# A change to a kernel

A Trainium2 kernel in raw Bass. Each change is traced through the code before it is run; then its result is given, and at the end why.

## The inputs

From the reference program:

~~~python
kernel_name = 'mk_macaron_d1_jaxref_r8_f661d2'
_drawn_inputs = setup_inputs
def setup_inputs(seed: int=0):
    np.random.seed(seed)
    _w = jnp.asarray
    def _L0_attn_setup():
        import jax, jax.numpy as jnp
        import numpy as np
        W_SEG = 256
        R = 4
        H = 16
        key = jax.random.key(seed)
        k0, k1, k2 = jax.random.split(key, 3)
        B, S, Hid = (2, 1024, 128)
        X = jax.random.normal(k0, (B, S, Hid), dtype=jnp.float32)
        Wq = jax.random.normal(k1, (Hid, Hid), dtype=jnp.float32) * 0.02
        bq = jnp.zeros((Hid,), jnp.float32)
        Wkv = jax.random.normal(k2, (Hid, 2 * Hid), dtype=jnp.float32) * 0.02
        bkv = jnp.zeros((2 * Hid,), jnp.float32)
        return {'X': X, 'Wq': Wq, 'bq': bq, 'Wkv': Wkv, 'bkv': bkv}
    _L0_attn_in = _L0_attn_setup()
    def _L0_ffn_setup():
        import jax, jax.numpy as jnp
        import numpy as np
        B, S, D, H, E = (4, 256, 128, 512, 8)
        key = jax.random.key(seed)
        ks = jax.random.split(key, 8)
        s_d = 1.0 / np.sqrt(D)
        s_h = 1.0 / np.sqrt(H)
        return {'x': jax.random.normal(ks[0], (B, S, D), dtype=jnp.float32), 'gate_w': jax.random.uniform(ks[1], (E, D), jnp.float32, -s_d, s_d), 'gate_b': jax.random.uniform(ks[2], (E,), jnp.float32, -s_d, s_d), 'w1': jax.random.uniform(ks[3], (E, H, D), jnp.float32, -s_d, s_d), 'b1': jax.random.uniform(ks[4], (E, H), jnp.float32, -s_d, s_d), 'w2': jax.random.uniform(ks[5], (E, D, H), jnp.float32, -s_h, s_h), 'b2': jax.random.uniform(ks[6], (E, D), jnp.float32, -s_h, s_h)}
    _L0_ffn_in = _L0_ffn_setup()
    _d = {'L0_attn_X': _L0_attn_in['X'], 'L0_attn_Wq': _L0_attn_in['Wq'], 'L0_attn_bq': _L0_attn_in['bq'], 'L0_attn_Wkv': _L0_attn_in['Wkv'], 'L0_attn_bkv': _L0_attn_in['bkv'], 'L0_ffn_gate_w': _L0_ffn_in['gate_w'], 'L0_ffn_gate_b': _L0_ffn_in['gate_b'], 'L0_ffn_w1': _L0_ffn_in['w1'], 'L0_ffn_b1': _L0_ffn_in['b1'], 'L0_ffn_w2': _L0_ffn_in['w2'], 'L0_ffn_b2': _L0_ffn_in['b2']}
    _x0 = _d['L0_attn_X']
    _d['L0_attn_X'] = jax.random.normal(jax.random.fold_in(jax.random.key(seed), 1), (32, 256, 128), dtype=_x0.dtype)
    del _x0
    return _d
def setup_inputs(seed=0):
    import zlib
    import numpy as np
    out = dict(_drawn_inputs(seed))
    spreads = {'L0_attn_bq': (0.0, 0.8), 'L0_attn_bkv': (0.0, 0.1)}
    factors = {'L0_attn_Wq': 8.0, 'L0_attn_Wkv': 2.919}
    for name, (base, spread) in spreads.items():
        noise = np.random.default_rng([zlib.crc32(name.encode()), seed]).standard_normal(out[name].shape)
        drawn = base * np.exp(spread * noise) if base else spread * noise
        out[name] = jnp.asarray(drawn.astype(out[name].dtype))
    for name, factor in factors.items():
        out[name] = (out[name] * factor).astype(out[name].dtype)
    return out
~~~

## The kernel

This version passes the check below.

~~~python
from contextlib import ExitStack
import numpy as np
import concourse.bass as bass
from concourse import mybir
ALU = mybir.AluOpType
ACT = mybir.ActivationFunctionType
AX = mybir.AxisListType
F32 = mybir.dt.float32
BF16 = mybir.dt.bfloat16
I32 = mybir.dt.int32
U32 = mybir.dt.uint32
P = 128
HEADS, HEAD_DIM, R = 16, 8, 4
CLASS_HEADS = HEADS // R
CLASS_CH = CLASS_HEADS * HEAD_DIM
ROWS = CLASS_HEADS // 2
PAIR = 2 * (HEAD_DIM + 1)
C_IDENT, C_TRI, C_IOTA, C_LOWER, C_HEAD, C_END = 0, 128, 256, 264, 336, 340
def shape_constants(experts):
    c = np.zeros((P, C_END), np.float32)
    k = np.arange(P)
    c[:, C_IDENT:C_IDENT + P] = k[:, None] == k[None, :]
    c[:, C_TRI:C_TRI + P] = k[:, None] < k[None, :]
    e = np.arange(experts)
    c[:, C_IOTA:C_IOTA + experts] = e - experts
    c[:, C_LOWER:C_LOWER + (experts + 1) * experts] = (e[None, :] < np.arange(experts + 1)[:, None]).reshape(1, -1)
    c[:, C_HEAD:C_HEAD + CLASS_HEADS] = (k[:, None] % CLASS_CH) // HEAD_DIM == np.arange(CLASS_HEADS)[None, :]
    return c
def macaron_kernel(nc, x, w_qkv, b_qkv, gate_w, gate_b, w1, b1, w2, b2, consts, out):
    TOKENS, D = x.shape
    E = gate_w.shape[1]
    HID = w1.shape[2]
    HC = HID // P
    CHUNKS = TOKENS // (P * R)
    HEAD = 6
    TAIL = 4
    MAIN = CHUNKS - TAIL
    groups = {(0, 0): (0, HEAD, 0), (0, 1): (HEAD, CHUNKS - HEAD, 1), (1, 0): (0, MAIN, 1), (1, 1): (MAIN, TAIL, 0)}
    phases = list(groups)
    norms = {("ffn0", 0): HEAD, ("ffn0", HEAD): CHUNKS - HEAD, ("attn", 0): HEAD, ("attn", HEAD): MAIN - HEAD,
             ("ffn1", 0): HEAD, ("attn", MAIN): TAIL, ("ffn1", HEAD): MAIN - HEAD,
             ("ffn1", MAIN): TAIL // 2, ("ffn1", MAIN + TAIL // 2): TAIL - TAIL // 2}
    TG_MAX = max(chunks for _, chunks, _ in groups.values()) * R
    EARLY_QUADS = 2
    QUAD = 4
    SEQ = P // 2
    AHEAD = 2
    QUARTER = P // R
    LOGIT_BANKS, RANK_BANK = (4, 6, 3), 7
    GATE_BANKS = 2
    sizes = [[chunks * R for _, chunks, buffer in groups.values() if buffer == b] for b in range(2)]
    MIN_TILES = [min(n) for n in sizes]
    MAX_TILES = [max(n) + E for n in sizes]
    LOADED_TILES = [-(-(n + AHEAD) // QUAD) * QUAD for n in MAX_TILES]
    ROWS_CAP = [n * P for n in LOADED_TILES]
    EPS = 1e-5
    FILLS, SPARES = 4, 2
    FILL = [n * D // P // FILLS for n in ROWS_CAP]
    SCALE = float(1.0 / np.sqrt(HEAD_DIM))
    QKV = 3 * CLASS_CH
    sorted_in = [nc.dram_tensor(f"sorted_in{b}", (ROWS_CAP[b], D), F32, kind="Internal").ap() for b in range(2)]
    sorted_out = [nc.dram_tensor(f"sorted_out{b}", (MAX_TILES[b] * P, D), F32, kind="Internal").ap() for b in range(2)]
    x_chunks = x.rearrange("(c p r) d -> p c (r d)", p=P, r=R)
    out_chunks = out.rearrange("(c p r) d -> p c (r d)", p=P, r=R)
    with ExitStack() as ctx:
        def sb(name, shape, dt=F32):
            return ctx.enter_context(nc.sbuf_tensor(name, shape, dt))
        def sem(name):
            return ctx.enter_context(nc.semaphore(name))
        bank = [ctx.enter_context(nc.psum_tensor(f"bank{i}", [P, 512], F32)) for i in range(8)]
        cst = sb("cst", [P, C_END])
        ident = cst[:, C_IDENT:C_IDENT + P]
        expert_iota = cst[:, C_IOTA:C_IOTA + E]
        lower = cst[:, C_LOWER:C_LOWER + (E + 1) * E].rearrange("p (i e) -> p i e", e=E)
        head_mask = cst[:, C_HEAD:C_HEAD + CLASS_HEADS]
        tri = sb("tri", [P, P], BF16)
        ones = sb("ones", [P, P], BF16)
        w1_sb = sb("w1_sb", [P, E, HID])
        w2_sb = sb("w2_sb", [P, E, HC, D])
        b1_sb = sb("b1_sb", [P, E * HC])
        b2_sb = sb("b2_sb", [P, E, D])
        gate_sb = sb("gate_sb", [P, QUARTER])
        gate_b_sb = sb("gate_b_sb", [P, E])
        wqkv_sb = sb("wqkv_sb", [P, R, QKV])
        bqkv_sb = sb("bqkv_sb", [P, R, QKV])
        x_sb = sb("x_sb", [P, CHUNKS, R * D])
        xn_sb = sb("xn_sb", [P, CHUNKS, R, D])
        kinds = {"attn": "attn", "ffn0": "ffn", "ffn1": "ffn"}
        by_use = {name: {kind: sb(f"{name}_{kind}", shape) for kind in ("attn", "ffn")} for name, shape in
                  (("stats", [P, CHUNKS * R, 6]), ("mean", [P, CHUNKS * R]), ("rstd", [P, CHUNKS * R]),
                   ("offset", [P, CHUNKS * R]))}
        stats, mean, rstd, offset = ({use: by_use[name][kind] for use, kind in kinds.items()}
                                     for name in ("stats", "mean", "rstd", "offset"))
        var = sb("var", [P, TG_MAX])
        diff = sb("diff", [P, TG_MAX])
        m2 = sb("m2", [P, TG_MAX])
        std = sb("std", [P, TG_MAX])
        xnT = sb("xnT", [P, 2, R, P])
        logitsT = sb("logitsT", [P, 2, P])
        logits = sb("logits", [P, TG_MAX, E])
        top = sb("top", [P, TG_MAX])
        hit = sb("hit", [P, TG_MAX, E])
        first = sb("first", [P, TG_MAX])
        onehot = sb("onehot", [P, TG_MAX, E], BF16)
        place = sb("place", [P, TG_MAX, E])
        tiles_i = sb("tiles_i", [P, E], I32)
        starts_m = sb("starts_m", [P, E + 1, E])
        starts_f = sb("starts_f", [P, E + 1])
        starts = {k: sb(f"starts_{k[0]}{k[1]}", [P, E + 1], I32) for k in phases}
        rows_f = sb("rows_f", [P, TG_MAX])
        rows = {k: sb(f"rows_{k[0]}{k[1]}", [P, groups[k][1] * R], U32) for k in phases}
        zeros = sb("zeros", [P, max(FILL)])
        tiles = [sb(f"tiles{b}", [P, LOADED_TILES[b], D]) for b in range(2)]
        x_stage = sb("x_stage", [P, D])
        xT = sb("xT", [P, P])
        hT = sb("hT", [P, HC, P])
        V_SLOTS = 3
        qk = sb("qk", [P, 2, R, CLASS_CH])
        q_by_class = sb("q_by_class", [P, R, P])
        k_by_head = sb("k_by_head", [P, CLASS_HEADS, P])
        v_pairs = sb("v_pairs", [P, V_SLOTS, R, ROWS, 2, PAIR])
        row_max = sb("row_max", [P, R * CLASS_HEADS])
        probs = sb("probs", [P, 2, R, CLASS_HEADS * SEQ])
        probsT = sb("probsT", [P, R * ROWS, P])
        inv_sum = sb("inv_sum", [P, R * CLASS_HEADS])
        attended = sb("attended", [P, R * CLASS_HEADS, HEAD_DIM])
        consts_loaded, weights_loaded = sem("consts_loaded"), sem("weights_loaded")
        XL = 8
        x_loaded = [sem(f"x_loaded{i}") for i in range(XL)]
        experts_loaded, halved = sem("experts_loaded"), sem("halved")
        gate_cleared = sem("gate_cleared")
        zeros_ready = sem("zeros_ready")
        padded = [sem(f"padded{b}") for b in range(2)]
        spares_filled = sem("spares_filled")
        v_done = sem("v_done")
        blocks_cleared = sem("blocks_cleared")
        var_ready, std_ready = sem("var_ready"), sem("std_ready")
        rstd_ready = sem("rstd_ready")
        xn_ready = [sem(f"xn_ready{c}") for c in range(CHUNKS)]
        xnT_done, xnT_copied = sem("xnT_done"), sem("xnT_copied")
        logitsT_done, logitsT_copied = sem("logitsT_done"), sem("logitsT_copied")
        logits_done, onehot_ready, ranks_done = sem("logits_done"), sem("onehot_ready"), sem("ranks_done")
        routed = sem("routed")
        scattered = {k: sem(f"scattered_{k[0]}{k[1]}") for k in phases}
        tiles_loaded = {k: sem(f"tiles_loaded_{k[0]}{k[1]}") for k in phases}
        early_loaded = {k: sem(f"early_loaded_{k[0]}{k[1]}") for k in phases if k[1] == 1}
        x_staged = {k: sem(f"x_staged_{k[0]}{k[1]}") for k in phases}
        xT_done = {k: sem(f"xT_done_{k[0]}{k[1]}") for k in phases}
        xT_copied = {k: sem(f"xT_copied_{k[0]}{k[1]}") for k in phases}
        h_done = {k: sem(f"h_done_{k[0]}{k[1]}") for k in phases}
        relu_v = {k: sem(f"relu_v_{k[0]}{k[1]}") for k in phases}
        relu_a = {k: sem(f"relu_a_{k[0]}{k[1]}") for k in phases}
        y_done = {k: sem(f"y_done_{k[0]}{k[1]}") for k in phases}
        y_copied = {k: sem(f"y_copied_{k[0]}{k[1]}") for k in phases}
        y_stored = {k: sem(f"y_stored_{k[0]}{k[1]}") for k in phases}
        experts_done, pe_phases, v_phases = sem("experts_done"), sem("pe_phases"), sem("v_phases")
        gathered = [sem(f"gathered{c}") for c in range(CHUNKS)]
        ffn_added = [sem(f"ffn_added{c}") for c in range(CHUNKS)]
        qkv_done, qk_ready, v_ready = sem("qkv_done"), sem("qk_ready"), sem("v_ready")
        qT_done, q_ready, kT_done, k_ready = sem("qT_done"), sem("q_ready"), sem("kT_done"), sem("k_ready")
        scores_done, shifted, exp_done = sem("scores_done"), sem("shifted"), sem("exp_done")
        probsT_done, probsT_copied = sem("probsT_done"), sem("probsT_copied")
        ctx_done, ctx_used = sem("ctx_done"), sem("ctx_used")
        out_stored = sem("out_stored")
        block = ctx.enter_context(nc.Block())
        norm_phase = {step: i for i, step in enumerate(norms)}
        transposed = [("ffn0", 0, CHUNKS), ("attn", 0, MAIN), ("ffn1", 0, MAIN), ("attn", MAIN, TAIL),
                      ("ffn1", MAIN, TAIL)]
        norm_at = {step: i for i, step in enumerate(
            (use, at + j) for use, at, chunks in transposed for j in range(chunks))}
        batch_of = {(use, at + j): (use, at) for (use, at), chunks in norms.items() for j in range(chunks)}
        norm_round = {"ffn0": 1, "attn": 2, "ffn1": 3}
        deviations = {0: {HEAD - 4: [("attn", HEAD)], HEAD: [("ffn1", 0)], MAIN - 1: [("attn", MAIN)]},
                      MAIN: {TAIL // 2 + 1: [("ffn1", MAIN)]}}
        scaled_at_end = {0: {}, MAIN: {TAIL - 1: [("ffn1", MAIN + c) for c in range(TAIL // 2)]}}
        late_moments = {0: {}, MAIN: {}}
        for c in range(HEAD, MAIN):
            late_moments[0].setdefault(max(0, HEAD - 5 - (MAIN - 1 - c) // 2), []).append(c)
        for c in range(MAIN, CHUNKS):
            late_moments[0].setdefault(HEAD - 3 + c - MAIN, []).append(c)
        FIRST_MOMENTS, FIRST_NORM = 0, E // 2
        ACT_SCALED = {0: HEAD - 2, 2: HEAD - 1}
        POOL_SCALED = 5
        EARLY = (CHUNKS - HEAD) // 2
        def score_batches(k):
            tg = groups[k][1] * R
            return [slice(i, min(tg, i + 4 * R)) for i in range(0, tg, 4 * R)]
        onehot_base = {k: sum(len(score_batches(p)) for p in phases[:i]) for i, k in enumerate(phases)}
        logits_base = {k: sum(groups[p][1] for p in phases[:i]) for i, k in enumerate(phases)}
        route_phase = {k: i for i, k in enumerate(phases)}
        attention_runs = [(0, MAIN), (MAIN, TAIL)]
        def end_of(eng, k, e):
            eng.wait_ge(routed, route_phase[k] + 1)
            return eng.value_load(starts[k][0:1, e + 1:e + 2], min_val=e + 1, max_val=MAX_TILES[groups[k][2]])
        def expert_bounds(eng, k):
            return [0] + [end_of(eng, k, e) for e in range(E)]
        def expert_total(eng, k):
            return eng.value_load(starts[k][0:1, E:E + 1], min_val=E, max_val=MAX_TILES[groups[k][2]])
        def add_ffn(eng, f, c):
            eng.wait_ge(gathered[c], 16 * R * (f + 1))
            eng.tensor_tensor(x_sb[:, c, :], x_sb[:, c, :], xn_sb[:, c, :, :].rearrange("p r d -> p (r d)"),
                              ALU.add).then_inc(ffn_added[c], 1)
        def scale(eng, use, c):
            for r in range(R):
                i = c * R + r
                last = eng.tensor_scalar(xn_sb[:, c, r, :], x_sb[:, c, r * D:(r + 1) * D], mean[use][:, i:i + 1],
                                         rstd[use][:, i:i + 1], ALU.subtract, ALU.mult)
            last.then_inc(xn_ready[c], 1)
        @block.sync
        def _(sp):
            per = CHUNKS // XL
            for i in range(XL):
                sp.dma_start(x_sb[:, i * per:(i + 1) * per, :],
                             x_chunks[:, i * per:(i + 1) * per, :]).then_inc(x_loaded[i], 16)
            def pad(b):
                fill = sorted_in[b].rearrange("(n p k) d -> n p (k d)", p=P, n=FILLS)
                for n in range(FILLS):
                    sp.dma_start(fill[n], zeros[:, 0:FILL[b]]).then_inc(padded[b], 16)
            sp.wait_ge(zeros_ready, 1)
            pad(0)
            sp.dma_start(w1_sb[:], w1).then_inc(experts_loaded, 16)
            sp.dma_start(b1_sb[:], b1).then_inc(experts_loaded, 16)
            sp.dma_start(w2_sb[:], w2).then_inc(experts_loaded, 16)
            sp.dma_start(b2_sb[:], b2.partition_broadcast(P)).then_inc(experts_loaded, 16)
            pad(1)
            for b in range(2):
                spare = sorted_out[b][MIN_TILES[b] * P:MAX_TILES[b] * P, :].rearrange("(p k) d -> p (k d)", p=P)
                for n in range(SPARES):
                    w = spare.shape[1] // SPARES
                    sp.dma_start(spare[:, n * w:(n + 1) * w], zeros[:, 0:w]).then_inc(spares_filled, 16)
            def load_tiles(k, behind):
                _, chunks, b = groups[k]
                quads_in = sorted_in[b].rearrange("(m q p) d -> m p q d", p=P, q=QUAD)
                sp.wait_ge(scattered[k], 16 * chunks * R)
                total = expert_total(sp, k)
                if not behind:
                    sp.dma_start(tiles[b][:, 0:QUAD, :], quads_in[0]).then_inc(tiles_loaded[k], 16)
                with sp.Fori(behind or 1, (total + (AHEAD + QUAD - 1)) // QUAD) as m:
                    sp.wait_ge(tiles_loaded[k], 16 * m)
                    sp.dma_start(tiles[b][:, bass.ds(QUAD * m, QUAD), :],
                                 quads_in[bass.ds(m, 1)]).then_inc(tiles_loaded[k], 16)
            def store_tiles(k):
                b = groups[k][2]
                tiles_out = sorted_out[b].rearrange("(n p) d -> n p d", p=P)
                with sp.Fori(0, expert_total(sp, k)) as i:
                    sp.wait_ge(y_copied[k], i + 2)
                    sp.dma_start(tiles_out[bass.ds(i, 1)], tiles[b][:, bass.ds(i, 1), :]).then_inc(y_stored[k], 16)
            sp.wait_ge(spares_filled, 16 * 2 * SPARES)
            for f in range(2):
                load_tiles((f, 0), 0)
                store_tiles((f, 0))
                load_tiles((f, 1), EARLY_QUADS)
                store_tiles((f, 1))
            for c in range(CHUNKS):
                sp.wait_ge(ffn_added[c], 2)
                sp.dma_start(out_chunks[:, c, :], x_sb[:, c, :]).then_inc(out_stored, 16)
            sp.wait_ge(out_stored, 16 * CHUNKS)
        @block.gpsimd
        def _(pool):
            nc.gpsimd.memset(gate_sb[:], 0.0).then_inc(gate_cleared, 1)
            nc.gpsimd.memset(zeros[:], 0.0).then_inc(zeros_ready, 1)
            nc.gpsimd.memset(q_by_class[:], 0.0).then_inc(blocks_cleared, 1)
            nc.gpsimd.memset(v_pairs[:], 0.0).then_inc(blocks_cleared, 1)
            pool.wait_ge(blocks_cleared, 2)
            for h in range(2):
                s = slice(h * SEQ, (h + 1) * SEQ)
                at = h * (HEAD_DIM + 1) + HEAD_DIM
                for slot in range(V_SLOTS):
                    columns = v_pairs[s, slot, :, :, :, at:at + 1].rearrange("p r w b o -> p r (w b o)")
                    nc.gpsimd.memset(columns, 1.0).then_inc(blocks_cleared, 1)
            pool.wait_ge(blocks_cleared, 2 + 2 * V_SLOTS)
            def scatter(k):
                at, chunks, b = groups[k]
                pool.wait_ge(routed, route_phase[k] + 1)
                pool.wait_ge(padded[b], 16 * FILLS)
                for t in range(chunks * R):
                    pool.indirect_dma_start(
                        out=sorted_in[b], out_offset=bass.IndirectOffsetOnAxis(ap=rows[k][:, t:t + 1], axis=0),
                        in_=xn_sb[:, at + t // R, t % R, :], in_offset=None).then_inc(scattered[k], 16)
            def gather(k):
                at, chunks, b = groups[k]
                pool.wait_ge(spares_filled, 16 * 2 * SPARES)
                pool.wait_ge(y_stored[k], 16 * expert_total(pool, k))
                pool.sem_inc(experts_done, 1)
                for j in range(chunks + 1):
                    if j < chunks:
                        for r in range(R):
                            t = j * R + r
                            pool.indirect_dma_start(
                                out=xn_sb[:, at + j, r, :], out_offset=None, in_=sorted_out[b],
                                in_offset=bass.IndirectOffsetOnAxis(ap=rows[k][:, t:t + 1], axis=0),
                            ).then_inc(gathered[at + j], 16)
                    if j >= 1 and k != phases[-1]:
                        add_ffn(pool, k[0], at + j - 1)
            def scale_some(step, chunks):
                pool.wait_ge(rstd_ready, norm_phase[step] + 1)
                for c in range(step[1], step[1] + chunks):
                    scale(pool, step[0], c)
            def load_early(k):
                _, chunks, b = groups[k]
                pool.wait_ge(scattered[k], 16 * chunks * R)
                for m in range(EARLY_QUADS):
                    pool.dma_start(tiles[b][:, QUAD * m:QUAD * (m + 1), :],
                                   sorted_in[b].rearrange("(m q p) d -> m p q d", p=P, q=QUAD)[m]).then_inc(early_loaded[k], 16)
            scatter((0, 0))
            scatter((0, 1))
            load_early((0, 1))
            gather((0, 0))
            scale_some(("attn", 0), POOL_SCALED)
            gather((0, 1))
            scale_some(("ffn1", 0), HEAD)
            scale_some(("attn", MAIN), TAIL // 2)
            scatter((1, 0))
            scatter((1, 1))
            load_early((1, 1))
            gather((1, 0))
            gather((1, 1))
        @block.scalar
        def _(act):
            act.dma_start(cst[:], consts).then_inc(consts_loaded, 16)
            act.dma_start(gate_b_sb[:], gate_b.partition_broadcast(P)).then_inc(weights_loaded, 16)
            act.dma_start(wqkv_sb[:], w_qkv).then_inc(weights_loaded, 16)
            act.dma_start(bqkv_sb[:], b_qkv.partition_broadcast(P)).then_inc(weights_loaded, 16)
            act.wait_ge(gate_cleared, 1)
            act.dma_start(gate_sb[:, 0:E], gate_w).then_inc(weights_loaded, 16)
            def deviation(step):
                act.wait_ge(var_ready, norm_phase[step] + 1)
                n = norms[step] * R
                nc.scalar.activation(std[:, 0:n], var[:, 0:n], ACT.Sqrt).then_inc(std_ready, 1)
            def scale_a(use, c):
                act.wait_ge(rstd_ready, norm_phase[batch_of[use, c]] + 1)
                for r in range(R):
                    i = c * R + r
                    last = nc.scalar.activation(xn_sb[:, c, r, :], x_sb[:, c, r * D:(r + 1) * D], ACT.Identity,
                                                bias=offset[use][:, i:i + 1], scale=rstd[use][:, i:i + 1])
                last.then_inc(xn_ready[c], 1)
            def copy_xnT(n, banks=1):
                act.wait_ge(xnT_done, n + 1)
                nc.scalar.activation(xnT[:, n % 2, :, :], bank[n % banks][:, :], ACT.Copy).then_inc(xnT_copied, 1)
            def experts(k, bounds, between=None):
                act.wait_ge(experts_loaded, 64)
                act.sem_inc(relu_a[k], HC // 2)
                def copy_xT(i):
                    act.wait_ge(xT_done[k], i + 1)
                    nc.scalar.activation(xT[:], bank[6][:, 0:P], ACT.Copy).then_inc(xT_copied[k], 1)
                copy_xT(0)
                for e in range(E):
                    with act.Fori(bounds[e], bounds[e + 1]) as i:
                        for c in range(0, HC // 2):
                            act.wait_ge(h_done[k], HC * i + c + 1)
                            nc.scalar.activation(hT[:, c, :], bank[c][:, 0:P], ACT.Relu,
                                                 bias=b1_sb[:, e * HC + c:e * HC + c + 1]).then_inc(relu_a[k], 1)
                        copy_xT(i + 1)
                    if between:
                        between(e)
            def attention(at, chunks):
                base = norm_at["attn", at]
                def split_q(j):
                    act.wait_ge(qT_done, at + j + 1)
                    for r in range(R):
                        s = slice(r * CLASS_CH, (r + 1) * CLASS_CH)
                        last = nc.scalar.activation(q_by_class[s, r, :], bank[2][s, 0:P], ACT.Copy)
                    last.then_inc(q_ready, 1)
                def split_k(j):
                    act.wait_ge(kT_done, at + j + 1)
                    for h in range(CLASS_HEADS):
                        last = nc.scalar.activation(k_by_head[:, h, :], bank[3][:, 0:P], ACT.Copy,
                                                    scale=head_mask[:, h:h + 1])
                    last.then_inc(k_ready, 1)
                def softmax_exp(j):
                    n = at + j
                    for s in range(2):
                        act.wait_ge(shifted, 2 * n + s + 1)
                        part = probs[:, n % 2, 2 * s:2 * s + 2, :]
                        nc.scalar.activation(part, part, ACT.Exp, scale=SCALE).then_inc(exp_done, 1)
                def copy_probsT(j):
                    n = at + j
                    for s in range(2):
                        act.wait_ge(probsT_done, 2 * n + s + 1)
                        nc.scalar.activation(probsT[:, 4 * s:4 * s + 4, :], bank[6 + s][:, :],
                                             ACT.Copy).then_inc(probsT_copied, 1)
                copy_xnT(base)
                copy_xnT(base + 1)
                for j in range(2):
                    split_q(j)
                    split_k(j)
                softmax_exp(0)
                for j in range(chunks):
                    if j + 2 < chunks:
                        copy_xnT(base + j + 2)
                    if POOL_SCALED <= at + j + 3 < MAIN:
                        scale_a("attn", at + j + 3)
                    copy_probsT(j)
                    for step in deviations[at].get(j, ()):
                        deviation(step)
                    if j + 2 < chunks:
                        split_q(j + 2)
                        split_k(j + 2)
                    if j + 1 < chunks:
                        softmax_exp(j + 1)
                    for use, c in scaled_at_end[at].get(j, ()):
                        scale_a(use, c)
            def gate(k, inside=(), scaled=None):
                at, chunks, _ = groups[k]
                for j in range(chunks + 1):
                    if j == 1:
                        for step in inside:
                            deviation(step)
                    if j < chunks:
                        copy_xnT(norm_at[f"ffn{k[0]}", at + j], GATE_BANKS)
                    if j >= 1:
                        i = j - 1
                        act.wait_ge(logitsT_done, logits_base[k] + i + 1)
                        nc.scalar.activation(logitsT[:, i % 2, :], bank[(2, 5)[i % 2]][:, 0:P],
                                             ACT.Copy).then_inc(logitsT_copied, 1)
                    for use, c in (scaled or {}).get(j, ()):
                        scale_a(use, c)
            def first_attn(e):
                if e == FIRST_NORM:
                    deviation(("attn", 0))
            deviation(("ffn0", 0))
            gate((0, 0), scaled={j: [("ffn0", c)] for j, c in ACT_SCALED.items()})
            deviation(("ffn0", HEAD))
            gate((0, 1))
            act.wait_ge(experts_loaded, 64)
            nc.scalar.activation(w2_sb[:], w2_sb[:], ACT.Copy, scale=0.5).then_inc(halved, 1)
            nc.scalar.activation(b2_sb[:], b2_sb[:], ACT.Copy, scale=0.5).then_inc(halved, 1)
            next_bounds = [0]
            experts((0, 0), expert_bounds(act, (0, 0)), lambda e: next_bounds.append(end_of(act, (0, 1), e)))
            experts((0, 1), next_bounds, first_attn)
            act.wait_ge(blocks_cleared, 2 + 2 * V_SLOTS)
            attention(*attention_runs[0])
            gate((1, 0), [("ffn1", HEAD)])
            attention(*attention_runs[1])
            gate((1, 1), [("ffn1", MAIN + TAIL // 2)])
            next_bounds = [0]
            experts((1, 0), expert_bounds(act, (1, 0)), lambda e: next_bounds.append(end_of(act, (1, 1), e)))
            experts((1, 1), next_bounds)
        @block.vector
        def _(dve):
            count = [0]
            def done(ins):
                count[0] += 1
                return ins.then_inc(v_done, 1)
            def own():
                dve.wait_ge(v_done, count[0])
            dve.wait_ge(consts_loaded, 16)
            done(nc.vector.tensor_copy(tri[:], cst[:, C_TRI:C_TRI + P]))
            done(nc.vector.memset(ones[:], 1.0))
            def moments(use, c):
                for r in range(R):
                    done(nc.vector.bn_stats(stats[use][:, c * R + r, :], x_sb[:, c, r * D:(r + 1) * D]))
            def variance(step):
                use, at = step
                n = norms[step] * R
                t = slice(at * R, at * R + n)
                own()
                mu = mean[use][:, t]
                me, mo = stats[use][:, t, 1], stats[use][:, t, 4]
                done(nc.vector.tensor_tensor(mu, me, mo, ALU.add))
                done(nc.vector.tensor_tensor(diff[:, 0:n], me, mo, ALU.subtract))
                done(nc.vector.tensor_tensor(m2[:, 0:n], stats[use][:, t, 2], stats[use][:, t, 5], ALU.add))
                own()
                done(nc.vector.tensor_scalar(mu, mu, 0.5, None, ALU.mult))
                done(nc.vector.tensor_tensor(diff[:, 0:n], diff[:, 0:n], diff[:, 0:n], ALU.mult))
                done(nc.vector.tensor_scalar(m2[:, 0:n], m2[:, 0:n], 1.0 / D, EPS, ALU.mult, ALU.add))
                own()
                if norm_phase[step]:
                    dve.wait_ge(std_ready, norm_phase[step])
                nc.vector.scalar_tensor_tensor(out=var[:, 0:n], in0=diff[:, 0:n], scalar=0.25, in1=m2[:, 0:n],
                                               op0=ALU.mult, op1=ALU.add).then_inc(var_ready, 1)
            def invert(step):
                use, at = step
                n = norms[step] * R
                dve.wait_ge(std_ready, norm_phase[step] + 1)
                t = slice(at * R, at * R + n)
                done(nc.vector.reciprocal(rstd[use][:, t], std[:, 0:n]))
                own()
                nc.vector.scalar_tensor_tensor(out=offset[use][:, t], in0=mean[use][:, t], scalar=-1.0,
                                               in1=rstd[use][:, t], op0=ALU.mult, op1=ALU.mult).then_inc(rstd_ready, 1)
                dve.wait_ge(rstd_ready, norm_phase[step] + 1)
            def normalise(step, others=()):
                variance(step)
                invert(step)
                for c in range(step[1], step[1] + norms[step]):
                    if c not in others:
                        scale(dve, step[0], c)
            def per_expert(ap, w):
                return ap.unsqueeze(1).to_broadcast([P, w, E])
            def pick(k):
                def per_token(ap):
                    return ap.unsqueeze(2).to_broadcast([P, ap.shape[1], E])
                for b, some in enumerate(score_batches(k)):
                    w = some.stop - some.start
                    dve.wait_ge(logits_done, logits_base[k] + some.stop // R)
                    done(nc.vector.tensor_tensor(
                        logits[:, some, :],
                        bank[LOGIT_BANKS[b]][:, 0:w * QUARTER].rearrange("p (t e) -> p t e", e=QUARTER)[:, :, 0:E],
                        per_expert(gate_b_sb[:], w), ALU.add))
                    own()
                    done(nc.vector.tensor_reduce(top[:, some], logits[:, some], AX.X, ALU.max))
                    own()
                    done(nc.vector.tensor_tensor(hit[:, some], logits[:, some], per_token(top[:, some]), ALU.is_ge))
                    own()
                    done(nc.vector.tensor_tensor(hit[:, some], hit[:, some], per_expert(expert_iota, w), ALU.mult))
                    own()
                    done(nc.vector.tensor_reduce(first[:, some], hit[:, some], AX.X, ALU.min))
                    own()
                    nc.vector.tensor_tensor(onehot[:, some], per_expert(expert_iota, w), per_token(first[:, some]),
                                            ALU.is_equal).then_inc(onehot_ready, 1)
            def place_rows(k):
                tg = groups[k][1] * R
                t = slice(0, tg)
                dve.wait_ge(ranks_done, route_phase[k] + 1)
                ranks = bank[RANK_BANK][:, 0:(tg + 1) * E].rearrange("p (t e) -> p t e", e=E)
                done(nc.vector.tensor_scalar(tiles_i[:], ranks[:, tg, :], float(P - 1), None, ALU.add))
                own()
                done(nc.vector.tensor_scalar(tiles_i[:], tiles_i[:], P.bit_length() - 1, None,
                                             ALU.arith_shift_right))
                own()
                done(nc.vector.scalar_tensor_tensor(
                    out=starts_m[:], in0=tiles_i[:].unsqueeze(1).to_broadcast([P, E + 1, E]), scalar=1.0,
                    in1=lower, op0=ALU.max, op1=ALU.mult))
                own()
                done(nc.vector.tensor_reduce(starts_f[:], starts_m[:], AX.X, ALU.add))
                own()
                done(nc.vector.scalar_tensor_tensor(out=place[:, t], in0=per_expert(starts_f[:, 0:E], tg), scalar=float(P),
                                                    in1=ranks[:, 0:tg, :], op0=ALU.mult, op1=ALU.add))
                done(nc.vector.tensor_copy(starts[k][:], starts_f[:]))
                own()
                done(nc.vector.tensor_tensor(place[:, t], place[:, t], onehot[:, t], ALU.mult))
                own()
                done(nc.vector.tensor_reduce(rows_f[:, t], place[:, t], AX.X, ALU.add))
                own()
                nc.vector.tensor_copy(rows[k][:], rows_f[:, t]).then_inc(routed, 1)
            def experts(k, bounds, between=None):
                dve.wait_ge(halved, 2)
                own()
                if k in early_loaded:
                    dve.wait_ge(early_loaded[k], 16 * EARLY_QUADS)
                    dve.sem_inc(tiles_loaded[k], 16 * EARLY_QUADS)
                dve.sem_inc(y_copied[k], 1)
                dve.sem_inc(relu_v[k], HC // 2)
                tiles_b = tiles[groups[k][2]]
                def stage(i):
                    dve.wait_ge(tiles_loaded[k], 16 * (i // QUAD + 1))
                    nc.vector.tensor_copy(x_stage[:].unsqueeze(1), tiles_b[:, bass.ds(i, 1), :]).then_inc(x_staged[k], 1)
                def relu(i, e):
                    for c in range(HC // 2, HC):
                        dve.wait_ge(h_done[k], HC * i + c + 1)
                        nc.vector.tensor_scalar(hT[:, c, :], bank[c][:, 0:P], b1_sb[:, e * HC + c:e * HC + c + 1], 0.0,
                                                ALU.add, ALU.max).then_inc(relu_v[k], 1)
                    dve.wait_ge(xT_done[k], i + 2)
                    stage(i + 2)
                def take_output(following, e):
                    dve.wait_ge(y_done[k], following)
                    nc.vector.tensor_tensor(tiles_b[:, bass.ds(following - 1, 1), :], bank[4][:, 0:D].unsqueeze(1),
                                            b2_sb[:, e:e + 1, :], ALU.add).then_inc(y_copied[k], 1)
                stage(0)
                dve.wait_ge(xT_done[k], 1)
                stage(1)
                relu(0, 0)
                for e in range(E):
                    with dve.Fori(bounds[e] + 1, bounds[e + 1]) as i:
                        take_output(i, e)
                        relu(i, e)
                    take_output(bounds[e + 1], e)
                    if e + 1 < E:
                        relu(bounds[e + 1], e + 1)
                    if between:
                        between(e)
                dve.wait_ge(x_staged[k], bounds[E] + AHEAD)
                dve.sem_inc(v_phases, 1)
            def attn_moments(c):
                dve.wait_ge(ffn_added[c], 1)
                moments("attn", c)
            def first_attn(e):
                lo, hi = [min(max(0, i - FIRST_MOMENTS) * HEAD // (FIRST_NORM + 1 - FIRST_MOMENTS), HEAD)
                          for i in (e, e + 1)]
                for c in range(lo, hi):
                    attn_moments(c)
                if e == FIRST_NORM:
                    variance(("attn", 0))
                if e == FIRST_NORM + 1:
                    invert(("attn", 0))
            def attention(at, chunks, meanwhile=lambda: None):
                def take_qkv(j):
                    n = at + j
                    dve.wait_ge(qkv_done, n + 1)
                    qkv = bank[1][:, 0:R * QKV].rearrange("p (r n) -> p r n", r=R)
                    nc.vector.tensor_tensor(qk[:].rearrange("p s r n -> p r s n"),
                                            qkv[:, :, 0:2 * CLASS_CH].rearrange("p r (s n) -> p r s n", s=2),
                                            bqkv_sb[:, :, 0:2 * CLASS_CH].rearrange("p r (s n) -> p r s n", s=2),
                                            ALU.add).then_inc(qk_ready, 1)
                    for b in range(2):
                        s = slice(b * SEQ, (b + 1) * SEQ)
                        for h in range(2):
                            col = h * (HEAD_DIM + 1)
                            def pair(ap):
                                return ap[s, :, 2 * CLASS_CH:].rearrange("p r (w h d) -> p r w h d", h=2,
                                                                         d=HEAD_DIM)[:, :, :, h, :]
                            last = nc.vector.tensor_tensor(
                                v_pairs[h * SEQ:(h + 1) * SEQ, n % V_SLOTS, :, :, b, col:col + HEAD_DIM],
                                pair(qkv), pair(bqkv_sb), ALU.add)
                    last.then_inc(v_ready, 1)
                def shift(j):
                    n = at + j
                    for s in range(2):
                        dve.wait_ge(scores_done, 2 * n + s + 1)
                        sc = bank[4 + s][:, :].rearrange("p (h q) -> p h q", q=SEQ)
                        m = row_max[:, 8 * s:8 * s + 8]
                        done(nc.vector.tensor_reduce(m, sc, AX.X, ALU.max))
                        own()
                        nc.vector.tensor_tensor(
                            probs[:, n % 2, 2 * s:2 * s + 2, :].rearrange("p r (h q) -> p (r h) q", q=SEQ), sc,
                            m.unsqueeze(2).to_broadcast([P, 8, SEQ]), ALU.subtract).then_inc(shifted, 1)
                def attend(j):
                    n = at + j
                    dve.wait_ge(ctx_done, n + 1)
                    got = bank[1][:, 0:R * ROWS * PAIR].rearrange("p (w d) -> p w d", d=HEAD_DIM + 1)
                    done(nc.vector.reciprocal(inv_sum[:], got[:, :, HEAD_DIM]))
                    own()
                    nc.vector.tensor_tensor(attended[:], got[:, :, 0:HEAD_DIM],
                                            inv_sum[:].unsqueeze(2).to_broadcast([P, R * CLASS_HEADS, HEAD_DIM]),
                                            ALU.mult).then_inc(ctx_used, 1)
                    dve.wait_ge(ctx_used, n + 1)
                    chunk = x_sb[:, n, :]
                    mine = bass.AP(chunk.tensor, chunk.offset, [chunk.ap[0], [D + HEAD_DIM, R], [R * HEAD_DIM, CLASS_HEADS],
                                                                [1, HEAD_DIM]])
                    done(nc.vector.tensor_tensor(mine, mine, attended[:].rearrange("p (r h) d -> p r h d", r=R), ALU.add))
                    own()
                    moments("ffn1", n)
                take_qkv(0)
                meanwhile()
                take_qkv(1)
                shift(0)
                for j in range(chunks):
                    if j + 2 < chunks:
                        take_qkv(j + 2)
                    if j + 1 < chunks:
                        shift(j + 1)
                    for step in deviations[at].get(j, ()):
                        invert(step)
                    attend(j)
                    for c in late_moments[at].get(j, ()):
                        attn_moments(c)
                    for step in deviations[at].get(j + 1, ()):
                        variance(step)
            def first_moments(at, chunks):
                for c in range(at, at + chunks):
                    dve.wait_ge(x_loaded[c * XL // CHUNKS], 16)
                    moments("ffn0", c)
            first_moments(0, HEAD)
            normalise(("ffn0", 0), ACT_SCALED.values())
            first_moments(HEAD, EARLY)
            dve.wait_ge(weights_loaded, 64)
            pick((0, 0))
            place_rows((0, 0))
            first_moments(HEAD + EARLY, CHUNKS - HEAD - EARLY)
            normalise(("ffn0", HEAD))
            bounds = expert_bounds(dve, (0, 0))
            pick((0, 1))
            place_rows((0, 1))
            next_bounds = [0]
            experts((0, 0), bounds, lambda e: next_bounds.append(end_of(dve, (0, 1), e)))
            experts((0, 1), next_bounds, first_attn)
            dve.wait_ge(blocks_cleared, 2 + 2 * V_SLOTS)
            attention(*attention_runs[0])
            normalise(("ffn1", HEAD))
            for c in range(MAIN + TAIL // 2, CHUNKS):
                scale(dve, "attn", c)
            pick((1, 0))
            attention(*attention_runs[1], lambda: place_rows((1, 0)))
            normalise(("ffn1", MAIN + TAIL // 2))
            bounds = expert_bounds(dve, (1, 0))
            pick((1, 1))
            place_rows((1, 1))
            next_bounds = [0]
            experts((1, 0), bounds, lambda e: next_bounds.append(end_of(dve, (1, 1), e)))
            experts((1, 1), next_bounds)
            at, chunks, _ = groups[1, 1]
            for c in range(at, at + chunks):
                add_ffn(dve, 1, c)
        @block.tensor
        def _(pe):
            def transpose_xn(use, c, banks=1):
                n = norm_at[use, c]
                pe.wait_ge(xn_ready[c], norm_round[use])
                if n >= banks:
                    pe.wait_ge(xnT_copied, n + 1 - banks)
                for r in range(R):
                    last = nc.tensor.transpose(bank[n % banks][:, r * P:(r + 1) * P], xn_sb[:, c, r, :], ident)
                last.then_inc(xnT_done, 1)
            def gate(k):
                at, chunks, _ = groups[k]
                use = f"ffn{k[0]}"
                base = norm_at[use, at]
                scored = logits_base[k]
                for j in range(chunks + 2):
                    if j < chunks:
                        transpose_xn(use, at + j, GATE_BANKS)
                    if 1 <= j <= chunks:
                        i = j - 1
                        pe.wait_ge(xnT_copied, base + i + 1)
                        for r in range(R):
                            last = nc.tensor.matmul(bank[(2, 5)[i % 2]][r * QUARTER:(r + 1) * QUARTER, 0:P],
                                                    gate_sb[:], xnT[:, (base + i) % 2, r, :], start=True, stop=True)
                        last.then_inc(logitsT_done, 1)
                    if j >= 2:
                        i = j - 2
                        pe.wait_ge(logitsT_copied, scored + i + 1)
                        nc.tensor.transpose(bank[LOGIT_BANKS[i // 4]][:, i % 4 * P:(i % 4 + 1) * P],
                                            logitsT[:, i % 2, :], ident).then_inc(logits_done, 1)
            def rank(k):
                tg = groups[k][1] * R
                for b, some in enumerate(score_batches(k)):
                    pe.wait_ge(onehot_ready, onehot_base[k] + b + 1)
                    for t in range(some.start, some.stop):
                        last = nc.tensor.matmul(bank[RANK_BANK][:, (t + 1) * E:(tg + 1) * E].rearrange("p (t e) -> p t e", e=E),
                                                ones[:], onehot[:, t:t + 1, :].to_broadcast([P, tg - t, E]),
                                                start=(t == 0), stop=(t == tg - 1), skip_group_check=True)
                        if t == some.start:
                            nc.tensor.matmul(bank[RANK_BANK][:, some.start * E:some.stop * E], tri[:],
                                             onehot[:, some].rearrange("p t e -> p (t e)"),
                                             start=False, stop=False, skip_group_check=True)
                last.then_inc(ranks_done, 1)
            def experts(k, bounds, between=None):
                pe.wait_ge(halved, 2)
                pe.wait_ge(routed, 2 * k[0] + 2)
                def transpose_x(i):
                    pe.wait_ge(x_staged[k], i + 1)
                    nc.tensor.transpose(bank[6][:, 0:P], x_stage[:], ident).then_inc(xT_done[k], 1)
                def hidden(i, e):
                    pe.wait_ge(xT_copied[k], i + 1)
                    for c in range(HC):
                        nc.tensor.matmul(bank[c][:, 0:P], w1_sb[:, e, c * P:(c + 1) * P], xT[:],
                                         start=True, stop=True).then_inc(h_done[k], 1)
                    transpose_x(i + 1)
                def output(following, e):
                    pe.wait_ge(y_copied[k], following)
                    for c in range(HC):
                        pe.wait_ge(relu_a[k] if c < HC // 2 else relu_v[k], HC // 2 * following + c % (HC // 2) + 1)
                        last = nc.tensor.matmul(bank[4][:, 0:D], hT[:, c, :], w2_sb[:, e, c, :],
                                                start=(c == 0), stop=(c == HC - 1))
                    last.then_inc(y_done[k], 1)
                transpose_x(0)
                hidden(0, 0)
                for e in range(E):
                    with pe.Fori(bounds[e] + 1, bounds[e + 1]) as i:
                        output(i, e)
                        hidden(i, e)
                    output(bounds[e + 1], e)
                    if e + 1 < E:
                        hidden(bounds[e + 1], e + 1)
                    if between:
                        between(e)
                pe.wait_ge(xT_copied[k], bounds[E] + 1)
                pe.sem_inc(pe_phases, 1)
            def attention(at, chunks, meanwhile=lambda: None, after=lambda j: None):
                base = norm_at["attn", at]
                def project(j):
                    n = base + j
                    m = at + j
                    pe.wait_ge(xnT_copied, n + 1)
                    if m >= 1:
                        pe.wait_ge(v_ready, m)
                    if j >= 3:
                        pe.wait_ge(ctx_used, m - 2)
                    for r in range(R):
                        last = nc.tensor.matmul(bank[1][:, r * QKV:(r + 1) * QKV], xnT[:, n % 2, r, :],
                                                wqkv_sb[:, r, :], start=True, stop=True)
                    last.then_inc(qkv_done, 1)
                def transpose_qk(j):
                    pe.wait_ge(qk_ready, at + j + 1)
                    for s, done in ((0, qT_done), (1, kT_done)):
                        nc.tensor.transpose(bank[2 + s][:, 0:P], qk[:, s, :, :].rearrange("p r n -> p (r n)"),
                                            ident).then_inc(done, 1)
                def scores(j):
                    n = at + j
                    pe.wait_ge(q_ready, n + 1)
                    pe.wait_ge(k_ready, n + 1)
                    for r in range(R):
                        if n >= 1 and r % 2 == 0:
                            pe.wait_ge(shifted, 2 * n - 1 + r // 2)
                        for b in range(2):
                            s = slice(b * SEQ, (b + 1) * SEQ)
                            last = nc.tensor.matmul(bank[4 + r // 2][s, (r % 2) * 256:(r % 2) * 256 + 256],
                                                    q_by_class[:, r, s], k_by_head[:, :, s], start=True, stop=True)
                        if r % 2:
                            last.then_inc(scores_done, 1)
                def transpose_probs(j):
                    n = at + j
                    for s in range(2):
                        pe.wait_ge(exp_done, 2 * n + s + 1)
                        for u in range(4):
                            r, w = 2 * s + u // 2, u % 2
                            last = nc.tensor.transpose(bank[6 + s][:, u * P:(u + 1) * P],
                                                       probs[:, n % 2, r, w * P:(w + 1) * P], ident)
                        last.then_inc(probsT_done, 1)
                def weigh_values(j):
                    n = at + j
                    pe.wait_ge(v_ready, min(n + 3, at + chunks))
                    if j >= chunks - 2:
                        pe.wait_ge(ctx_used, n)
                    for s in range(2):
                        pe.wait_ge(probsT_copied, 2 * n + s + 1)
                        for u in range(4 * s, 4 * s + 4):
                            for b in range(2):
                                q = slice(b * SEQ, (b + 1) * SEQ)
                                last = nc.tensor.matmul(bank[1][q, u * PAIR:(u + 1) * PAIR], probsT[:, u, q],
                                                        v_pairs[:, n % V_SLOTS, u // ROWS, u % ROWS, b, :],
                                                        start=True, stop=True)
                    last.then_inc(ctx_done, 1)
                transpose_xn("attn", at)
                transpose_xn("attn", at + 1)
                project(0)
                meanwhile()
                transpose_qk(0)
                project(1)
                scores(0)
                transpose_qk(1)
                for j in range(chunks):
                    if j + 2 < chunks:
                        transpose_xn("attn", at + j + 2)
                    if j + 1 < chunks:
                        scores(j + 1)
                    if j + 2 < chunks:
                        project(j + 2)
                    transpose_probs(j)
                    if j + 2 < chunks:
                        transpose_qk(j + 2)
                    weigh_values(j)
                    after(j)
                pe.wait_ge(ctx_used, at + chunks)
            def load_bounds(j):
                for e in range(j * E // TAIL, (j + 1) * E // TAIL):
                    bounds.append(end_of(pe, (1, 0), e))
            pe.wait_ge(consts_loaded, 16)
            pe.wait_ge(weights_loaded, 64)
            gate((0, 0))
            rank((0, 0))
            gate((0, 1))
            rank((0, 1))
            next_bounds = [0]
            experts((0, 0), expert_bounds(pe, (0, 0)), lambda e: next_bounds.append(end_of(pe, (0, 1), e)))
            experts((0, 1), next_bounds)
            pe.wait_ge(blocks_cleared, 2 + 2 * V_SLOTS)
            attention(*attention_runs[0])
            gate((1, 0))
            bounds = [0]
            attention(*attention_runs[1], lambda: rank((1, 0)), load_bounds)
            gate((1, 1))
            rank((1, 1))
            next_bounds = [0]
            experts((1, 0), bounds, lambda e: next_bounds.append(end_of(pe, (1, 1), e)))
            experts((1, 1), next_bounds)
def kernel(L0_attn_X, L0_attn_Wq, L0_attn_bq, L0_attn_Wkv, L0_attn_bkv, L0_ffn_gate_w, L0_ffn_gate_b,
           L0_ffn_w1, L0_ffn_b1, L0_ffn_w2, L0_ffn_b2):
    import concourse.bacc as bacc
    from concourse.bass_utils import run_bass_kernel_spmd
    shape = np.shape(L0_attn_X)
    d = shape[-1]
    e, hid, _ = np.shape(L0_ffn_w1)
    def by_class(w, parts):
        w = np.asarray(w).reshape(-1, parts, CLASS_HEADS, R, HEAD_DIM)
        return w.transpose(0, 3, 1, 2, 4).reshape(-1, R, parts * CLASS_CH)
    arrays = {
        "x": np.asarray(L0_attn_X).reshape(-1, d),
        "w_qkv": np.concatenate([by_class(L0_attn_Wq, 1), by_class(L0_attn_Wkv, 2)], axis=2),
        "b_qkv": np.concatenate([by_class(L0_attn_bq, 1), by_class(L0_attn_bkv, 2)], axis=2)[0],
        "gate_w": np.asarray(L0_ffn_gate_w).T,
        "gate_b": np.asarray(L0_ffn_gate_b),
        "w1": np.asarray(L0_ffn_w1).transpose(2, 0, 1),
        "b1": np.asarray(L0_ffn_b1).reshape(e * hid // P, P).T,
        "w2": np.asarray(L0_ffn_w2).reshape(e, d, hid // P, P).transpose(3, 0, 2, 1),
        "b2": np.asarray(L0_ffn_b2),
        "consts": shape_constants(e),
    }
    nc = bacc.Bacc("TRN2", target_bir_lowering=False, num_devices=1)
    maps, args = {}, []
    for name, a in arrays.items():
        a = np.ascontiguousarray(a)
        maps[f"in_{name}"] = a
        args.append(nc.dram_tensor(f"in_{name}", a.shape, mybir.dt.from_np(a.dtype), kind="ExternalInput").ap())
    args.append(nc.dram_tensor("out_x", arrays["x"].shape, F32, kind="ExternalOutput").ap())
    macaron_kernel(nc, *args)
    got = run_bass_kernel_spmd(nc, [maps], core_ids=[0])
    return got.results[0]["out_x"].reshape(shape)
~~~

## The check

Each version is built for the chip and then run in the instruction-level simulator with its race detector on. The run must end, and the outputs must be finite and agree with the reference within bounds. A version can fail by a data race, a semaphore race, a deadlock, NaN or inf, wrong values, a read of memory that it has not written, or a refusal by the build. The simulator fills memory that was never written with NaN and refuses most reads of bytes that still belong to an earlier tile.

## Change 1, to the kernel above

~~~diff
--- before.py
+++ after.py
@@ -32,8 +32,8 @@
     HID = w1.shape[2]
     HC = HID // P
     CHUNKS = TOKENS // (P * R)
-    HEAD = 6
-    TAIL = 4
+    HEAD = 7
+    TAIL = 6
     MAIN = CHUNKS - TAIL
     groups = {(0, 0): (0, HEAD, 0), (0, 1): (HEAD, CHUNKS - HEAD, 1), (1, 0): (0, MAIN, 1), (1, 1): (MAIN, TAIL, 0)}
     phases = list(groups)
~~~

### Trace

1. The diff has one hunk with two lines.
   - `HEAD = 6` becomes 7. It alters `groups`, `norms`, `deviations[0]`, `late_moments[0]`, `ACT_SCALED` and `EARLY`.
   - `TAIL = 4` becomes 6, so `MAIN` falls from 12 to 10. It alters `groups`, `norms`, both attention runs, tile counts, `scaled_at_end` and `load_bounds`.

2. Shapes. TOKENS is 8192, so CHUNKS = 16. The groups become (0,7,0), (7,9,1), (0,10,1) and (10,6,0). TG_MAX is 40, MIN_TILES [24, 36], MAX_TILES [36, 48] and LOADED_TILES [40, 52]. Before, LOADED_TILES were [36, 60], so `tiles` shrinks from 96 to 92 in total. FILL is [1280, 1664]. Each spare region is 12 tiles, giving w = 768, inside `zeros`. No bound is exceeded.

3. PSUM: do the larger groups still fit? Ten chunks need three score batches, and `LOGIT_BANKS` has three entries. The rank bank needs (40+1)*8 = 328 columns of 512. Group (1,1) now has two batches, in banks 4 and 6. Its gate follows `pe.wait_ge(ctx_used, at + chunks)`, by which point the probsT copies from bank 6 are complete. Closed.

4. Parity: group (0,1) starts at norm index 7, an odd number. `transpose_xn` for n=7 writes bank 1 and waits for xnT_copied ≥ 6, which covers n=5, the previous user of bank 1. The copy fills xnT slot 1 and the matmul reads `(base + i) % 2` = 1. The prior logitsT use, i=6, was consumed before the new gate began. The later bases 16, 26, 36 and 42 are even. Closed.

5. First FFN work. `ACT_SCALED` is {0: 5, 2: 6}, and PE needs those chunks only at j=5 and j=6. The `first_attn` splits i*7//5 are 0,1,2,4,5,7, so all seven chunks have moments before `variance(("attn", 0))`. These hold.

6. Attention run 0, batch ("attn", 7), chunks 7 to 9. The key is HEAD-4 = 3, so `for step in deviations[at].get(j + 1, ())` runs its variance at the end of j=2. Late moments use `max(0, HEAD - 5 - (MAIN - 1 - c) // 2)`: c=7 at j=1, and c=8 and c=9 at j=2. Late moments precede variance within a trip, so this batch is complete. ACT scales chunk 7 at j=4, after the invert at j=3.

7. Batch ("ffn1", 0): variance runs at the end of j=6, after `attend(6)`, so chunks 0 to 6 are covered.

8. Batch ("attn", 10), six chunks, 10 to 15. Are all moments ready? The line `late_moments[0].setdefault(HEAD - 3 + c - MAIN, [])` gives c=10 at j=4, 11 at 5, 12 at 6, 13 at 7, 14 at 8 and 15 at 9. The deviation key is MAIN-1 = 9, so variance runs at the end of j=8. Chunk 14 is in time; chunk 15 is one trip late. In the former version the last moments came at j=6 and variance at the end of j=10.

9. What does that variance read? n = 24 and t = 40:64, thus `stats["attn"][:, 40:64, ...]`. Entries 60:64 belong to chunk 15. The only writers of the attn stats are `moments("attn", c)` calls. The ffn0 and ffn1 uses have the separate `stats_ffn` buffer. Chunk 15 is absent from `first_attn`, so its first write is in trip 9. Entries 60:64 are never-written bytes, filled with NaN. `mu`, `diff`, `m2` and then `var` depend on them in four columns.

10. Could a semaphore delay the reader? `own()` waits only on already issued v_done increments. The queue is in program order, and the missing bn_stats comes after variance. The order is fixed on every schedule. NaN then goes through Sqrt and `rstd` into `scale(dve, "attn", 15)`, and on into q, k and v.

11. Remaining places. The second run has key 4, variance ("ffn1", 10) at the end of j=3, after attends 0 to 2. `scaled_at_end` is at j=5. `load_bounds` yields 0,1,2,4,5,6,8, so all eight experts are loaded. The waits of `attn_moments` depend on pool gathers that do not need this attention run. No cycle appears.

12. The expected fault is the certain NaN from chunk 15's attn statistics, late in the first attention run. Nothing earlier is found to fail. Since never-written memory holds NaN and no earlier tile owns these bytes, the likely report is NaN on the way; a report worded as an unwritten read is the near alternative.

Verdict before the run: it produces NaN or inf (chance of passing: 3 in 100).

### Result

The version read memory that it had not written, or went out of bounds.

~~~text
RuntimeError: Attempt to read data for sbuf tensor stats_attn (id: 19) accessed memory that's partially uninitialized
~~~

## Trying a fix

Steps 8 and 9 found this: `stats_attn` in the message is `stats["attn"]`, whose slice 40:64 is only partly written when variance ("attn", 10) runs. Chunk 15's moments must come no later than trip MAIN - 2 = 8; capping their schedule there keeps both new constants.

~~~diff
--- before.py
+++ after.py
@@ -178,5 +178,5 @@
             late_moments[0].setdefault(max(0, HEAD - 5 - (MAIN - 1 - c) // 2), []).append(c)
         for c in range(MAIN, CHUNKS):
-            late_moments[0].setdefault(HEAD - 3 + c - MAIN, []).append(c)
+            late_moments[0].setdefault(min(MAIN - 2, HEAD - 3 + c - MAIN), []).append(c)
         FIRST_MOMENTS, FIRST_NORM = 0, E // 2
         ACT_SCALED = {0: HEAD - 2, 2: HEAD - 1}
~~~

Chunks 10 to 15 now get their moments in trips 4, 5, 6, 7, 8 and 8, and variance runs at the end of trip 8 after its `own()`. The earlier wait on `ffn_added[15]` depends on the first FFN and Pool's gather, not on later attention, so no cycle arises. No buffer grows. The remaining risk is a fault in the second attention run or second FFN that the early stop hid; the group sizes, banks and waits there appear consistent. Chance of passing: 88 in 100.

The patched version passed the check.

The passing run confirms that the cap removes the unwritten read and that no other fault stops this version; the patched version was not run on a chip. The patch cures the fault, with both new constants kept. It moves only chunk 15's moments, from trip 9 to trip 8 beside chunk 14's, and so gives up one trip of slack for `ffn_added[15]`. Putting `HEAD - 4` in the same line would also meet the limit; no run tested it.

## Why change 1 failed

The rule comes from the code's issue order: every `attn_moments` call of a batch must be issued before the variance that reads the batch. That variance sits one trip before its deviation key, because the loop looks up `deviations[at].get(j + 1, ())`, and `own()` covers only what was issued before it. With 6 and 4 the same formulas were protected by slack: last moments in trip 6, variance at the end of trip 10. No chip run was made, but the code settles harm: chunk 15 would be normalised with mean and rstd from bytes that do not hold its attention statistics.

The trace in hindsight. Steps 8 to 10 reached the real cause. Step 8 decided it by comparing trip 9 for chunk 15 with variance at the end of trip 8, and step 8 holds.

Step 12 is false in "the likely report is NaN on the way": the simulator refused the read itself, so the propagation in step 10 was not reached. Step 12's named alternative, "a report worded as an unwritten read", is what came.

The failing run stopped before it could test step 11's second attention run. The patched version ran through it and passed, which agrees with that step's finding of no cycle.

To carry over. When a chunk-split constant changes in a schedule that spreads statistics over loop trips, compute the trip of the last producer and of the batch reader from their separate formulas, including any `j + 1` lookup. Check that every row the reader takes was issued first.
